# A change to a kernel

A Trainium2 kernel in Tile for eight cores. Each change is traced through the code before it is run; then its result is given, and at the end why.

## The inputs

From the reference program:

~~~python
kernel_name = 'mk_decoder_preln_d1_seqx_r4_60fcab'
~~~

The reference program's inputs, by name, type and shape, before any split over the cores:

~~~text
x: bfloat16 [2, 1024, 256]
ctx_768: bfloat16 [2, 77, 192]
L0_attn_Wq: bfloat16 [256, 256]
L0_attn_Wk: bfloat16 [256, 256]
L0_attn_Wv: bfloat16 [256, 256]
L0_attn_Wo: bfloat16 [256, 256]
L0_attn_last_k_init: bfloat16 [63, 16, 16]
L0_attn_last_v_init: bfloat16 [63, 16, 16]
L0_xattn_w_q: bfloat16 [256, 1024]
L0_xattn_w_k: bfloat16 [192, 1024]
L0_xattn_w_v: bfloat16 [192, 1024]
L0_xattn_w_out: bfloat16 [1024, 256]
L0_xattn_b_out: bfloat16 [256]
L0_ffn_shared_w1: bfloat16 [256, 1024]
L0_ffn_shared_b1: bfloat16 [1024]
L0_ffn_shared_w2: bfloat16 [1024, 256]
L0_ffn_shared_b2: bfloat16 [256]
L0_ffn_router_w: bfloat16 [256, 8]
L0_ffn_router_b: bfloat16 [8]
L0_ffn_exp_w1: bfloat16 [8, 256, 1024]
L0_ffn_exp_b1: bfloat16 [8, 1024]
L0_ffn_exp_w2: bfloat16 [8, 1024, 256]
L0_ffn_exp_b2: bfloat16 [8, 256]
~~~

## The kernel

This version passes the check below. Parts that the changes do not touch are left out, as marked.

~~~python
import concourse.bass as bass
import concourse.tile as tile
from concourse import mybir
from concourse.replica_groups import PhysicalAddress, get_dma_mask_from_physical, logical_to_physical_core_id
F32 = mybir.dt.float32
BF = mybir.dt.bfloat16
FP16 = mybir.dt.float16
I32 = mybir.dt.int32
U32 = mybir.dt.uint32
ET = mybir.EngineType
ACT = mybir.ActivationFunctionType
ALU = mybir.AluOpType
AX = mybir.AxisListType
PSUM = bass.MemoryType.PSUM
NEG = -1e30
def input_shard_spec():
    return {}
def kernel(tc, ins, outs):
    nc = tc.nc
    out = outs[0]
    x_d = ins["x"][:, :, :].flatten_outer_dims()
    with tc.tile_pool(name="cst", bufs=1) as cst, \
         tc.tile_pool(name="wk", bufs=1) as wk, \
         tc.tile_pool(name="rot", bufs=3) as rot:
        ab_cm = tc.tile_pool(name="ab", bufs=1)
        ab = ab_cm.__enter__()
        ones = cst.tile([128, 128], BF, name="ones")
        nc.vector.memset(ones[:], 1.0)
        psum_cm = tc.tile_pool(name="psum", bufs=8, space=PSUM)
        psum = psum_cm.__enter__()
        def bank(name="bk"):
            return psum.tile([128, 512], F32, tag="b", name=name)
        def bankh(name="bh"):
            return psum.tile([128, 1024], BF, tag="b", name=name)
        wrhs = ones[:, 0:1].to_broadcast([128, 512])
        def warm(n):
            wb = bank("wb")
            for _ in range(n):
                nc.tensor.matmul(wb[:], lhsT=ones[:], rhs=wrhs, start=True, stop=True, skip_group_check=True)
        wqkvo = {n: ab.tile([128, 2, 256], BF, name=f"ld{n}") for n in ("Wq", "Wk", "Wv", "Wo")}
        def load_w(eng, n):
            eng.dma_start(out=wqkvo[n][:], in_=ins[f"L0_attn_{n}"][:, :].rearrange("(t p) d -> p t d", p=128))
        load_w(nc.scalar, "Wq")
        load_w(nc.scalar, "Wk")
        kinit = ab.tile([64, 256], BF, name="kinit")
        vinit = ab.tile([128, 256], BF, name="vinit")
        nc.vector.memset(vinit[:], 0.0)
        pid = nc.sync.partition_id()
        xb = ab.tile([128, 2, 256], BF, name="xb")
        nc.sync.dma_start(out=xb[:], in_=x_d[bass.ds(pid * 256, 256), :].rearrange("(t p) d -> p t d", p=128))
        xh = ab.tile([64, 256], BF, name="xh")
# ... lines 52 to 56 left out
        ctx2 = ab.tile([77, 2, 192], BF, name="ctx2")
        nc.sync.dma_start(out=ctx2[:], in_=ins["ctx_768"][:, :, :].rearrange("b s c -> s b c"))
        wk2 = ab.tile([96, 2, 1024], BF, name="wk2")
        wv2 = ab.tile([96, 2, 1024], BF, name="wv2")
        nc.sync.dma_start(out=wk2[:], in_=ins["L0_xattn_w_k"][:, :].rearrange("(k p) o -> p k o", p=96))
        nc.sync.dma_start(out=wv2[:], in_=ins["L0_xattn_w_v"][:, :].rearrange("(k p) o -> p k o", p=96))
        wq2 = ab.tile([128, 2, 1024], BF, name="wq2")
        nc.sync.dma_start(out=wq2[:], in_=ins["L0_xattn_w_q"][:, :].rearrange("(k p) o -> p k o", p=128))
        wo2 = ab.tile([128, 8, 256], BF, name="wo2")
# ... lines 66 to 70 left out
        b1blk = cst.tile([128, 9, 128], BF, name="b1blk")
        b2e = cst.tile([128, 256], BF, name="b2e")
        ident = cst.tile([128, 128], BF, name="ident")
        mhalf = cst.tile([128, 3], F32, name="mhalf")
        shift = ab.tile([128, 128], BF, name="shift")
        maskT = ab.tile([128, 64], BF, name="maskT")
        kinit_p = ab.tile([128, 16, 32], BF, name="kinit_p")
        shf = ab.tile([128, 128], BF, name="shf")
        maskQ = ab.tile([128, 128], BF, name="maskQ")
        VA = ab.tile([128, 4, 16, 17], BF, name="VA")
# ... lines 81 to 93 left out
        fsel = cst.tile([128, 8], F32, name="fsel")
        bsel = cst.tile([128, 8], F32, name="bsel")
        mvA = ab.tile([128, 3, 2], F32, name="mvA")
        rsA = ab.tile([128, 3], F32, name="rsA")
# ... lines 98 to 105 left out
        for n in ("Wq", "Wk"):
            wT[n] = ab.tile([128, 2, 16, 32], BF, name=f"T{n}")
            nc.vector.memset(wT[n][:], 0.0)
        for n in ("Wv", "Wo"):
            wT[n] = ab.tile([128, 2, 256], BF, name=f"T{n}")
        flag = cst.tile([128, 1], F32, name="flag")
        nc.vector.tensor_copy(flag[:], fsel[:, bass.ds(pid_v, 1)])
        bfl = cst.tile([128, 1], F32, name="bfl")
        nc.vector.tensor_copy(bfl[:], bsel[:, bass.ds(pid_v, 1)])
        bigflag = cst.tile([128, 1], F32, name="bigflag")
        nc.vector.tensor_scalar(bigflag[:], flag[:], 1e30, None, op0=ALU.mult)
        nbfl = cst.tile([128, 1], F32, name="nbfl")
        nc.vector.tensor_scalar(nbfl[:], bfl[:], -1.0, 1.0, op0=ALU.mult, op1=ALU.add)
        nc.vector.tensor_scalar(shf[:], shift[:], flag[:], None, op0=ALU.mult)
        def ln_stats(mv, src, np_, name):
            st = rot.tile([128, 6], F32, tag="st", name=f"st_{name}")
            nc.vector.bn_stats(st[0:np_, :], src)
            nc.vector.bn_aggr(mv, st[0:np_, :])
        def ln_eps(rs, var):
            nc.vector.tensor_scalar(rs, var, 1e-5, None, op0=ALU.add)
        def ln_pow(rs):
            nc.gpsimd.tensor_tensor(rs, rs, mhalf[:, 0:1], ALU.pow)
        def ln_apply(dst, src, mu, rs):
            nc.vector.tensor_scalar(dst, src, mu, rs, op0=ALU.subtract, op1=ALU.mult)
        xn = ab.tile([128, 2, 256], BF, name="xn")
        xnh = ab.tile([128, 256], BF, name="xnh")
        nc.vector.memset(xnh[:], 0.0)
        xnT = ab.tile([128, 2, 320], BF, name="xnT")
        stA = [ab.tile([128, 6], F32, name=f"stA{i}") for i in range(3)]
# ... lines 135 to 139 left out
        ln_pow(rsA[:, 0:1])
        nc.vector.tensor_scalar(rsA[:, 1:2], mvA[:, 1, 1:2], 1e-5, bigflag[:], op0=ALU.add, op1=ALU.add)
        ln_pow(rsA[:, 1:2])
        nc.vector.bn_stats(stA[2][:], xb[:, 1, :])
# ... lines 144 to 151 left out
        def w_tr(n):
            pt = bankh(f"pt_{n}")
            for k in range(2):
                for o in range(2):
                    nc.tensor.transpose(pt[:, k * 256 + o * 128:k * 256 + o * 128 + 128],
                                        wqkvo[n][:, o, k * 128:(k + 1) * 128], ident[:])
            if n in ("Wq", "Wk"):
                src = pt[:, 0:512].rearrange("p (k h d) -> p k h d", k=2, d=16)
                if n == "Wq":
                    nc.scalar.activation(wT[n][:, :, :, 0:16], src, ACT.Copy, scale=0.25)
                else:
                    nc.scalar.copy(wT[n][:, :, :, 0:16], src)
            else:
                nc.scalar.copy(wT[n][:].rearrange("p a b -> p (a b)"), pt[:, 0:512])
        pt = bankh("pt_mask")
        for u in range(2):
            nc.tensor.transpose(pt[64 * u:64 * u + 64, 0:128], maskT[:], ident[:])
        nc.scalar.copy(maskQ[:], pt[:, 0:128])
        w_tr("Wq")
        w_tr("Wk")
        def x_tr(t):
            pt = bankh(f"pt_xn{t}")
            ptv = pt[:, 0:256].rearrange("p (k n) -> p k n", k=2)
            for k in range(2):
                nc.tensor.transpose(ptv[:, k, :], xn[:, t, k * 128:(k + 1) * 128], ident[:])
            nc.scalar.copy(xnT[:, :, 64 + 128 * t:192 + 128 * t], ptv)
        def x_trh():
            pt = bankh("pt_xnh")
            ptv = pt[:, 0:256].rearrange("p (k n) -> p k n", k=2)
            for k in range(2):
                nc.tensor.transpose(ptv[:, k, :], xnh[:, k * 128:(k + 1) * 128], ident[:])
            nc.vector.tensor_copy(xnT[:, :, 0:64], ptv[:, :, 0:64])
        QT = ab.tile([128, 4, 256], BF, name="QT")
        KT = ab.tile([128, 4, 320], BF, name="KT")
        V = {}
        def head_w(n, k, i):
            return wT[n][:, k, 4 * i:4 * i + 4, :].rearrange("p a b -> p (a b)")
        def a_q(t):
            pq = bank(f"pq{t}")
            for i in range(4):
                for k in range(2):
                    nc.tensor.matmul(pq[:, 128 * i:128 * i + 128], lhsT=head_w("Wq", k, i),
                                     rhs=xnT[:, k, 64 + 128 * t:192 + 128 * t], start=(k == 0), stop=(k == 1))
            nc.scalar.copy(QT[:, :, 128 * t:128 * t + 128], pq[:].rearrange("p (i n) -> p i n", i=4))
        def a_k(t):
            pk = bank(f"pk{t}")
            for i in range(4):
                for k in range(2):
                    nc.tensor.matmul(pk[:, 128 * i:128 * i + 128], lhsT=head_w("Wk", k, i),
                                     rhs=xnT[:, k, 64 + 128 * t:192 + 128 * t], start=(k == 0), stop=(k == 1))
            dst, src = KT[:, :, 64 + 128 * t:192 + 128 * t], pk[:].rearrange("p (i n) -> p i n", i=4)
            if t == 0:
                nc.vector.tensor_copy(dst, src)
            else:
                nc.scalar.copy(dst, src)
        def a_kh():
            pk = bank("pkh")
            for i in range(4):
                o = pk[:, 64 * i:64 * i + 64]
                for k in range(2):
                    nc.tensor.matmul(o, lhsT=head_w("Wk", k, i), rhs=xnT[:, k, 0:64], start=(k == 0), stop=(k == 1))
                nc.tensor.matmul(o, lhsT=kinit_p[:, 4 * i:4 * i + 4, :].rearrange("p a b -> p (a b)"),
                                 rhs=shf[:, 0:64], start=False, stop=True, skip_group_check=True)
            nc.scalar.copy(KT[:, :, 0:64], pk[:, 0:256].rearrange("p (i n) -> p i n", i=4))
        def a_v(c):
            pv = bank(f"pv{c}")
            for b in (2 * c, 2 * c + 1):
                o = pv[:, (b % 2) * 256:(b % 2) * 256 + 256]
                for k in range(2):
                    nc.tensor.matmul(o, lhsT=xnT[:, k, 64 * b:64 * b + 128], rhs=wT["Wv"][:, k, :],
                                     start=(k == 0), stop=(k == 1 and b > 0))
                if b == 0:
                    nc.tensor.matmul(o, lhsT=shf[:], rhs=vinit[:], start=False, stop=True)
            nc.scalar.copy(VA[:, 2 * c:2 * c + 2, :, 0:16], pv[:].rearrange("p (b h d) -> p b h d", b=2, d=16))
        maskQ4 = maskQ[:].unsqueeze(1).to_broadcast([128, 4, 128])
        maskT8 = maskT[:].unsqueeze(1).to_broadcast([128, 8, 64])
        def a_smask(t, rs=range(4)):
            V.setdefault(("s1", t), [])
            for r in rs:
                bk = bank(f"s1_{t}{r}")
                nc.tensor.matmul(bk[:], lhsT=ident[:], rhs=maskQ4, start=True, stop=True, skip_group_check=True)
                V["s1", t].append(bk)
        def a_scores(t):
            s1 = V["s1", t]
            for i in range(4):
                for u in range(2):
                    b = 2 * t + u
                    for r in range(4):
                        nc.tensor.matmul(s1[r][64 * u:64 * u + 64, 128 * i:128 * i + 128],
                                         lhsT=QT[32 * r:32 * r + 32, i, 64 * b:64 * b + 64],
                                         rhs=KT[32 * r:32 * r + 32, i, 64 * b:64 * b + 128],
                                         start=False, stop=True, skip_group_check=True)
        def a_max(t):
            s1 = V["s1", t]
            negm = ab.tile([128, 4, 4], BF, name=f"negm{t}")
            for r in range(4):
                nc.vector.tensor_reduce(out=negm[:, r, :], in_=s1[r][:].rearrange("p (i k) -> p i k", i=4), axis=AX.X,
                                        op=ALU.max, negate=True)
            V["negm", t] = negm
        def a_pmask(t, rs):
            for r in rs:
                bk = bank(f"s2_{t}{r}")
                nc.tensor.matmul(bk[:], lhsT=ident[:], rhs=maskT8, start=True, stop=True, skip_group_check=True)
                V["s2", t, r] = bk
        def a_probs(t):
            negm = V["negm", t]
            PT = ab.tile([128, 4, 4, 2, 64], BF, name=f"PT{t}")
            s2 = [V["s2", t, r] for r in range(4)]
            for r in range(4):
                for i in range(4):
                    nc.tensor.matmul(s2[r][:, 128 * i:128 * i + 128], lhsT=negm[:, r, i:i + 1].to_broadcast([128, 128]),
                                     rhs=ident[:], start=False, stop=True, skip_group_check=True)
            for i in range(4):
                for u in range(2):
# ... lines 266 to 272 left out
        def a_exp(t):
            for r in range(4):
                nc.scalar.activation(V["PT", t][:, r].rearrange("p i u q -> p (i u q)"), V["s2", t, r][:], ACT.Exp)
        def a_out(t):
            PT = V["PT", t]
            po = bank(f"po{t}")
            pov = po[:, 0:272].rearrange("p (h d) -> p h d", d=17)
            for r in range(4):
                for i in range(4):
                    h = 4 * i + r
                    for u in range(2):
                        nc.tensor.matmul(pov[64 * u:64 * u + 64, h, :], lhsT=PT[:, r, i, u, :], rhs=VA[:, 2 * t + u, h, :],
                                         start=True, stop=True, skip_group_check=True)
            V["pov", t] = pov
        def a_norm(t):
            pov = V["pov", t]
            rc = rot.tile([128, 16], F32, tag="rc", name=f"rc{t}")
            nc.vector.reciprocal(rc[:], pov[:, :, 16])
            ao = ab.tile([128, 16, 16], BF, name=f"ao{t}")
            nc.vector.tensor_tensor(ao[:], pov[:, :, 0:16], rc[:].unsqueeze(2).to_broadcast([128, 16, 16]), ALU.mult)
            V["ao", t] = ao
        def a_tr(t):
            ao = V["ao", t]
            pt = bankh(f"pt_ao{t}")
            aof = ao[:].rearrange("p h d -> p (h d)")
            for k in range(2):
                nc.tensor.transpose(pt[:, k * 128:(k + 1) * 128], aof[:, k * 128:(k + 1) * 128], ident[:])
            aoT = ab.tile([128, 2, 128], BF, name=f"aoT{t}")
            nc.vector.tensor_copy(aoT[:].rearrange("p a b -> p (a b)"), pt[:, 0:256])
            V["aoT", t] = aoT
        def a_res(t):
            py = bank(f"py{t}")
            nc.tensor.matmul(py[:, 0:256], lhsT=ident[:], rhs=xb[:, t, :], start=True, stop=False)
            V["x2", t] = py
        def a_proj(t):
            aoT, py = V["aoT", t], V["x2", t]
            for k in range(2):
                nc.tensor.matmul(py[:, 0:256], lhsT=aoT[:, k, :], rhs=wT["Wo"][:, k, :], start=False, stop=(k == 1))
        def a_keep(t):
            py = V["x2", t]
            x2b = ab.tile([128, 256], F32, name=f"x2b_{t}")
            nc.vector.tensor_tensor(x2b[:], py[:, 0:256], bo_bc[:], ALU.add)
            hi = ab.tile([128, 256], BF, name=f"x2hi_{t}")
            nc.gpsimd.tensor_copy(hi[:], x2b[:])
            lo = ab.tile([128, 256], BF, name=f"x2lo_{t}")
            nc.gpsimd.tensor_tensor(lo[:], x2b[:], hi[:], ALU.subtract)
            V["hl", t] = (hi, lo)
        def ln_s(t, src, tag):
            mv = rot.tile([128, 2], F32, tag="mv", name=f"mv_{tag}{t}")
            rs = rot.tile([128, 1], F32, tag="rs", name=f"rs_{tag}{t}")
            ln_stats(mv[:], src, 128, f"{tag}{t}")
            ln_eps(rs[:], mv[:, 1:2])
            ln_pow(rs[:])
            V["ln", t] = (src, mv, rs)
        def ln_p(t, tag):
            src, mv, rs = V["ln", t]
            xn_ = (wk if tag == "c" else ab).tile([128, 256], BF, name=f"xn{tag}_{t}")
            ln_apply(xn_[:], src, mv[:, 0:1], rs[:])
            V["xn" + tag, t] = xn_
        def ln_b(t, dstT, tag):
            xn_ = V["xn" + tag, t]
            pt = bankh(f"pt_xn{tag}{t}")
            for k in range(2):
                nc.tensor.transpose(pt[:, k * 128:(k + 1) * 128], xn_[:, k * 128:(k + 1) * 128], ident[:])
            nc.scalar.copy(dstT[:, :, 128 * t:128 * t + 128], pt[:, 0:256].rearrange("p (k n) -> p k n", k=2))
        xn2T = ab.tile([128, 2, 256], BF, name="xn2T")
        xn3T = wk.tile([128, 2, 256], BF, name="xn3T")
        ctxs = ab.tile([77, 192], BF, name="ctxs")
        ctxT = ab.tile([96, 2, 128], BF, name="ctxT")
        KT2 = ab.tile([128, 8, 128], BF, name="KT2")
        VA2 = ab.tile([77, 16, 65], BF, name="VA2")
        def ctx_sel():
            nc.gpsimd.memset(ctxT[:], 0.0)
            nc.gpsimd.memset(VA2[:, :, 64:65], 1.0)
            nc.gpsimd.tensor_scalar(ctxs[:], ctx2[:, 0, :], nbfl[0:77, :], None, op0=ALU.mult)
            nc.vector.scalar_tensor_tensor(ctxs[:], ctx2[:, 1, :], bfl[0:77, :], ctxs[:], op0=ALU.mult, op1=ALU.add)
        def ctx_tr():
            pt = bankh("pt_ctx")
            for k in range(2):
                nc.tensor.transpose(pt[0:96, k * 128:k * 128 + 77], ctxs[:, k * 96:(k + 1) * 96], ident[0:77, 0:77])
            nc.scalar.copy(ctxT[:, :, 0:77], pt[0:96, 0:256].rearrange("p (k n) -> p k n", k=2)[:, :, 0:77])
        def ctx_k(jj):
            pk = bank(f"pk2_{jj}")
            for j4 in range(4):
                j = jj * 4 + j4
                for k in range(2):
                    nc.tensor.matmul(pk[:, j4 * 128:(j4 + 1) * 128], lhsT=wk2[:, k, j * 128:(j + 1) * 128], rhs=ctxT[:, k, :],
                                     start=(k == 0), stop=(k == 1))
            nc.scalar.copy(KT2[:, jj * 4:(jj + 1) * 4, :].rearrange("p a b -> p (a b)"), pk[:])
        def ctx_v(jj):
            pv = bank(f"pv2_{jj}")
            for k in range(2):
                nc.tensor.matmul(pv[0:77, :], lhsT=ctxT[:, k, 0:77], rhs=wv2[:, k, jj * 512:(jj + 1) * 512],
                                 start=(k == 0), stop=(k == 1))
            nc.scalar.copy(VA2[:, jj * 8:(jj + 1) * 8, 0:64], pv[0:77, :].rearrange("p (h d) -> p h d", d=64))
        lstrict = cst.tile([128, 128], BF, name="lstrict")
        pat = cst.tile([128, 8, 256], BF, name="pat")
        iota = cst.tile([128, 512], FP16, name="iota")
        iota1 = cst.tile([128, 256], FP16, name="iota1")
        iota8 = cst.tile([128, 8], F32, name="iota8")
        ones8 = cst.tile([128, 8], F32, name="ones8")
        def route_consts():
            nc.gpsimd.affine_select(out=lstrict[:], in_=ones[:], pattern=[[1, 128]], compare_op=ALU.is_gt,
                                    fill=0.0, base=0, channel_multiplier=-1)
            nc.gpsimd.memset(pat[:], 1.0)
            nc.gpsimd.affine_select(out=pat[:], in_=pat[:], pattern=[[-1, 8], [0, 256]], compare_op=ALU.is_equal,
                                    fill=0.0, base=0, channel_multiplier=1)
            nc.gpsimd.iota(iota1[:], pattern=[[1, 256]], base=1, channel_multiplier=0, allow_small_or_imprecise_dtypes=True)
            nc.gpsimd.iota(iota[:], pattern=[[1, 512]], base=1, channel_multiplier=0, allow_small_or_imprecise_dtypes=True)
            nc.gpsimd.iota(iota8[:], pattern=[[1, 8]], base=0, channel_multiplier=0, allow_small_or_imprecise_dtypes=True)
            nc.gpsimd.memset(ones8[:], 1.0)
            nc.gpsimd.memset(euler[:], 2.718281828459045)
        def b_q(t):
            QT2 = ab.tile([128, 8, 128], BF, name=f"QT2_{t}")
            for jj in range(2):
                pq = bank(f"pq2_{t}{jj}")
                for j4 in range(4):
                    j = jj * 4 + j4
                    for k in range(2):
                        nc.tensor.matmul(pq[:, j4 * 128:(j4 + 1) * 128], lhsT=wq2[:, k, j * 128:(j + 1) * 128],
                                         rhs=xn2T[:, k, 128 * t:128 * t + 128], start=(k == 0), stop=(k == 1))
                dst = QT2[:, jj * 4:(jj + 1) * 4, :].rearrange("p a b -> p (a b)")
                if jj == 0 or t == 0:
                    nc.scalar.activation(dst, pq[:], ACT.Copy, scale=0.125)
                else:
                    nc.vector.tensor_scalar(dst, pq[:], 0.125, None, op0=ALU.mult)
            V["QT2", t] = QT2
        def b_scores(t):
            QT2 = V["QT2", t]
            negm = ab.tile([128, 2, 8], BF, name=f"negmx{t}")
# ... lines 403 to 414 left out
        def b_probs(t, jj):
            QT2, negm = V["QT2", t], V["negmx", t]
            if jj == 0:
                V["P2", t] = ab.tile([77, 2, 8, 128], BF, name=f"P2_{t}")
            P2 = V["P2", t]
            for jj in (jj,):
                s2 = [bank(f"x2_{t}{jj}{r}") for r in range(2)]
                for r in range(2):
                    for j4 in range(4):
                        j = jj * 4 + j4
                        nc.tensor.matmul(s2[r][:, j4 * 128:(j4 + 1) * 128], lhsT=negm[:, r, j:j + 1].to_broadcast([128, 128]),
                                         rhs=ident[:], start=(j4 == 0), stop=True, skip_group_check=True)
                for j4 in range(4):
                    j = jj * 4 + j4
# ... lines 429 to 431 left out
                V["x2s", t, jj] = s2
        def b_exp(t, jj, r):
            nc.scalar.activation(V["P2", t][:, r, jj * 4:jj * 4 + 4, :].rearrange("p a b -> p (a b)"),
                                 V["x2s", t, jj][r][0:77, :], ACT.Exp)
        def b_out(t, g):
            P2 = V["P2", t]
            if g == 0:
                V["ao2", t] = ab.tile([128, 16, 64], BF, name=f"ao2_{t}")
                V["ao2T", t] = ab.tile([128, 8, 128], BF, name=f"ao2T_{t}")
            rc2 = ab.tile([128, 4], F32, name=f"rc2_{t}{g}")
            po = bank(f"po2_{t}{g}")
            pov = po[:, 0:260].rearrange("p (h d) -> p h d", d=65)
            for hh in range(4):
                h = 4 * g + hh
                nc.tensor.matmul(pov[:, hh, :], lhsT=P2[:, h % 2, h // 2, :], rhs=VA2[:, h, :], start=True, stop=True,
                                 skip_group_check=True)
            V["po2", t, g] = (pov, rc2)
        def b_norm2(t, gs):
            for g in gs:
                pov, rc2 = V["po2", t, g]
                nc.vector.reciprocal(rc2[:], pov[:, :, 64])
            for g in gs:
                pov, rc2 = V["po2", t, g]
                nc.vector.tensor_tensor(V["ao2", t][:, 4 * g:4 * g + 4, :], pov[:, :, 0:64],
                                        rc2[:].unsqueeze(2).to_broadcast([128, 4, 64]), ALU.mult)
        def b_tr(t, g):
            ao2, ao2T = V["ao2", t], V["ao2T", t]
            ao2f = ao2[:].rearrange("p h d -> p (h d)")
            pt = bankh(f"pt_ao2{t}{g}")
            for j in range(4):
                nc.tensor.transpose(pt[:, j * 128:(j + 1) * 128], ao2f[:, (4 * g + j) * 128:(4 * g + j + 1) * 128], ident[:])
            V["pt2", t, g] = pt
        def b_ev(t, g, eng):
            dst = V["ao2T", t][:, 4 * g:4 * g + 4, :].rearrange("p a b -> p (a b)")
            (nc.scalar.copy if eng == "a" else nc.vector.tensor_copy)(dst, V["pt2", t, g][:, 0:512])
        def b_res(t):
            hi, lo = V["hl", t]
            py = bank(f"py2_{t}")
            nc.tensor.matmul(py[:, 0:256], lhsT=ident[:], rhs=hi[:], start=True, stop=False)
            nc.tensor.matmul(py[:, 0:256], lhsT=ident[:], rhs=lo[:], start=False, stop=False)
            V["x3", t] = py
        def b_proj(t, g):
            ao2T, py = V["ao2T", t], V["x3", t]
            for j in range(4 * g, 4 * g + 4):
                nc.tensor.matmul(py[:, 0:256], lhsT=ao2T[:, j, :], rhs=wo2[:, j, :], start=False, stop=(j == 7))
        acc = [None, None]
        acc_hl = [wk.tile([128, 256], BF, name=f"acc_{n}") for n in ("hi", "lo")]
        def acc_split():
            nc.gpsimd.tensor_copy(acc_hl[0][:], acc[1][:])
            nc.gpsimd.tensor_tensor(acc_hl[1][:], acc[1][:], acc_hl[0][:], ALU.subtract)
        def b_keep(t):
            acc[t] = wk.tile([128, 256], F32, name=f"acc{t}")
            nc.vector.tensor_tensor(acc[t][:], V["x3", t][:, 0:256], sb2_bc[:], ALU.add)
        M = wk.tile([128, 2, 8], BF, name="M")
        O = wk.tile([128, 2, 2, 8], F32, name="O")
        comb = wk.tile([128, 2, 128], BF, name="comb")
        nc.gpsimd.memset(comb[:], 0.0)
        wsel = wk.tile([128, 2, 2], F32, name="wsel")
        def router(t):
            pr = bank(f"pr{t}")
            for k in range(2):
                nc.tensor.matmul(pr[:, 0:8], lhsT=xn3T[:, k, 128 * t:128 * t + 128], rhs=rw[:, k, :], start=(k == 0), stop=(k == 1))
            V["pr", t] = pr
        lgt = wk.tile([128, 2, 8], F32, name="lgt")
        m8t = wk.tile([128, 2, 8], F32, name="m8t")
        ixt = wk.tile([128, 2, 8], U32, name="ixt")
        ixf = wk.tile([128, 2, 2], F32, name="ixf")
        lgm = wk.tile([128, 2, 9], F32, name="lgm")
        pw = wk.tile([128, 2, 9], F32, name="pw")
        euler = cst.tile([128, 18], F32, name="euler")
        def router_max(t):
            nc.vector.tensor_tensor(lgt[:, t, :], V["pr", t][:, 0:8], rb_bc[:], ALU.add)
            nc.vector.max(m8t[:, t, :], lgt[:, t, :])
        def router_idx(t):
            nc.vector.max_index(ixt[:, t, :], m8t[:, t, :], lgt[:, t, :])
            nc.vector.tensor_copy(ixf[:, t, :], ixt[:, t, 0:2])
        def router_sel(t):
            for a in range(2):
                nc.vector.tensor_scalar(O[:, t, a, :], iota8[:], ixf[:, t, a:a + 1], None, op0=ALU.is_equal)
            nc.vector.tensor_tensor(M[:, t, :], O[:, t, 0, :], O[:, t, 1, :], ALU.add)
        def router_exp(t):
            nc.vector.tensor_scalar(lgm[:, t, 0:8], lgt[:, t, :], m8t[:, t, 0:1], None, op0=ALU.subtract)
            nc.vector.tensor_scalar(lgm[:, t, 8:9], m8t[:, t, 1:2], m8t[:, t, 0:1], None, op0=ALU.subtract)
            nc.gpsimd.tensor_tensor(pw[:, t, :], euler[:, 0:9], lgm[:, t, :], ALU.pow)
        def router_w():
            zz = wk.tile([128, 2], F32, name="zz")
            dn = wk.tile([128, 2], F32, name="dn")
            nc.vector.tensor_reduce(out=zz[:], in_=pw[:, :, 0:8], axis=AX.X, op=ALU.add)
            e2 = pw[:, :, 8]
            nc.vector.scalar_tensor_tensor(dn[:], zz[:], 1e-9, e2, op0=ALU.mult, op1=ALU.add)
            nc.vector.tensor_scalar(dn[:], dn[:], 1.0, None, op0=ALU.add)
            nc.vector.reciprocal(wsel[:, :, 0], dn[:])
            nc.vector.tensor_tensor(wsel[:, :, 1], wsel[:, :, 0], e2, ALU.mult)
            for t in range(2):
                ctmp = rot.tile([128, 8], F32, tag="ctmp", name=f"ctmp{t}")
                nc.vector.tensor_scalar(ctmp[:], O[:, t, 0, :], wsel[:, t, 0:1], None, op0=ALU.mult)
                nc.vector.scalar_tensor_tensor(comb[:, t, 0:8], O[:, t, 1, :], wsel[:, t, 1:2], ctmp[:], op0=ALU.mult, op1=ALU.add)
        def bcast_row(name, src, n):
            t = cst.tile([128, n], BF, name=name)
            nc.sync.dma_start(out=t[:], in_=src.partition_broadcast(128))
            return t
        bo_bc = bcast_row("bo_bc", ins["L0_xattn_b_out"][:], 256)
        sb2_bc = bcast_row("sb2_bc", ins["L0_ffn_shared_b2"][:], 256)
        rb_bc = bcast_row("rb_bc", ins["L0_ffn_router_b"][:], 8)
        rw = cst.tile([128, 2, 8], BF, name="rw")
        nc.sync.dma_start(out=rw[:], in_=ins["L0_ffn_router_w"][:, :].rearrange("(k p) e -> p k e", p=128))
        nc.sync.dma_start(out=b1blk[0:8, 0:8, :], in_=ins["L0_ffn_exp_b1"][:, :].rearrange("e (t p) -> t e p", p=128))
        nc.sync.dma_start(out=b1blk[0:8, 8, :], in_=ins["L0_ffn_shared_b1"][:].rearrange("(t p) -> t p", p=128))
        nc.sync.dma_start(out=b2e[0:8, :], in_=ins["L0_ffn_exp_b2"][:, :])
        sw1 = cst.tile([128, 2, 1024], BF, name="sw1")
        sw2 = cst.tile([128, 8, 256], BF, name="sw2")
        nc.sync.dma_start(out=sw1[:], in_=ins["L0_ffn_shared_w1"][:, :].rearrange("(k p) f -> p k f", p=128))
        nc.sync.dma_start(out=sw2[:], in_=ins["L0_ffn_shared_w2"][:, :].rearrange("(k p) f -> p k f", p=128))
        ew1, ew2 = [], []
        for e in range(8):
            a = cst.tile([128, 2, 1024], BF, name=f"ew1_{e}")
            b = cst.tile([128, 8, 256], BF, name=f"ew2_{e}")
            nc.sync.dma_start(out=a[:], in_=ins["L0_ffn_exp_w1"][e, :, :].rearrange("(k p) f -> p k f", p=128))
            nc.sync.dma_start(out=b[:], in_=ins["L0_ffn_exp_w2"][e, :, :].rearrange("(k p) f -> p k f", p=128))
            ew1.append(a)
            ew2.append(b)
        b1T = wk.tile([128, 9, 8], F32, name="b1T")
        gw = wk.tile([128, 1], F32, name="gw")
        def gelu_warm():
            nc.scalar.activation(gw[:], mhalf[:, 0:1], ACT.Gelu)
        def b1_tr():
            pt = bank("pt_b1")
            for e in range(9):
                nc.tensor.matmul(pt[:, 8 * e:8 * e + 8], lhsT=b1blk[:, e, :], rhs=ident[:, 0:8], start=True, stop=True,
                                 skip_group_check=True)
            nc.vector.tensor_copy(b1T[:].rearrange("p e f -> p (e f)"), pt[:, 0:72])
# ... lines 563 to 676 left out
        router_exp(1)
        manual_cm.__exit__(None, None, None)
        psum_cm.__exit__(None, None, None)
        ab_cm.__exit__(None, None, None)
        fw_cm = tc.tile_pool(name="fw", bufs=1, reuse_waits="tile")
        fw = fw_cm.__enter__()
        ps_h_cm = tc.tile_pool(name="ps_h", bufs=4, space=PSUM, reuse_waits="tile")
        ps_h = ps_h_cm.__enter__()
        ps_a_cm = tc.tile_pool(name="ps_a", bufs=1, space=PSUM, reuse_waits="tile")
        ps_a = ps_a_cm.__enter__()
        ps_g_cm = tc.tile_pool(name="ps_g", bufs=2, space=PSUM, reuse_waits="tile")
        ps_g = ps_g_cm.__enter__()
        pacc = ps_a.tile([128, 2, 256], F32, name="pacc")
        py = ps_a.tile([128, 2, 256], F32, name="py")
        mine = fw.tile([128, 512], BF, name="mine")
        yT = fw.tile([128, 2, 768], BF, name="yT")
        PS = fw.tile([128, 2, 2, 512], BF, name="PS")
        PSs = fw.tile([128, 2, 512], BF, name="PSs")
        cntf = fw.tile([128, 8], F32, name="cntf")
        basef = fw.tile([128, 16], F32, name="basef")
        nc.gpsimd.memset(basef[:], 0.0)
        regs = fw.tile([1, 16], I32, name="regs")
        G = [fw.tile([128, 2, 256], BF, name=f"G{g}") for g in range(2)]
        cT = fw.tile([128, 256], BF, name="cT")
        hbs = [fw.tile([128, 2, 256], F32, name=f"hb{i}") for i in range(2)]
        with tc.manual_schedule(engines={ET.PE, ET.Activation, ET.DVE}):
            pe, ac, dv = nc.tensor, nc.scalar, nc.vector
            one = {ET.PE: pe.to_reg(1), ET.Activation: ac.to_reg(1), ET.DVE: dv.to_reg(1)}
            c256, c2 = ac.to_reg(256), ac.to_reg(2)
            p256, p2 = pe.to_reg(256), pe.to_reg(2)
            hS = fw.tile([128, 8, 256], BF, name="hS")
            def shared1(pc):
                ph = ps_h.tile([128, 2, 256], F32, tag="h", name=f"phS{pc}")
                for j in range(2):
                    f = 2 * pc + j
                    for k in range(2):
                        pe.matmul(ph[:, j, :], lhsT=sw1[:, k, f * 128:(f + 1) * 128], rhs=xn3T[:, k, :],
                                  start=(k == 0), stop=(k == 1))
                V["phS", pc] = ph
            def gelu_s(pc, js=range(2)):
                for j in js:
                    f = 2 * pc + j
                    ac.activation(hS[:, f, :], V["phS", pc][:, j, :], ACT.Gelu, bias=b1T[:, 8, f:f + 1])
            for pc in range(3):
                shared1(pc)
                gelu_s(pc)
            misc = ps_g.tile([128, 2, 256], F32, tag="g", name="misc")[:].rearrange("p a b -> p (a b)")
            pe.matmul(misc[:, 0:8], lhsT=lstrict[:], rhs=M[:, 0, :], start=True, stop=True, skip_group_check=True)
            pe.matmul(misc[:, 8:16], lhsT=ones[:], rhs=M[:, 0, :], start=False, stop=True, skip_group_check=True)
            pe.matmul(misc[:, 8:16], lhsT=lstrict[:], rhs=M[:, 1, :], start=False, stop=True, skip_group_check=True)
            for t in range(2):
                pe.matmul(misc[:, 16:24], lhsT=ones[:], rhs=M[:, t, :], start=False, stop=True, skip_group_check=True)
            shared1(3)
            dv.tensor_scalar(regs[:, 0:8], misc[0:1, 16:24], 1.0, None, op0=ALU.max)
            q = fw.tile([128, 2, 8], F32, name="q")
            PE_ = [fw.tile([128, 2, 256], BF, name=f"PE{e}") for e in range(8)]
            for t in range(2):
                dv.scalar_tensor_tensor(q[:, t, :], misc[:, 8 * t:8 * t + 8], 1.0, M[:, t, :], op0=ALU.add, op1=ALU.mult)
            def onehot(eng, e):
                for t in range(2):
                    eng.tensor_scalar(PE_[e][:, t, :], iota1[:], q[:, t, e:e + 1], None, op0=ALU.is_equal)
            onehot(dv, 0)
            dv.tensor_copy(cntf[:], misc[:, 16:24])
            onehot(dv, 1)
            dv.tensor_tensor_scan(basef[:, 1:9], ones8[:], cntf[:], 0.0, op0=ALU.mult, op1=ALU.add)
            onehot(dv, 2)
            dv.tensor_copy(regs[:, 8:16], basef[0:1, 0:8])
            for e in range(3, 6):
                onehot(dv, e)
            for e in range(6, 8):
                onehot(nc.gpsimd, e)
            acc_split()
            def shared2(fs):
                for f in fs:
                    for t in range(2):
                        pe.matmul(pacc[:, t, :], lhsT=hS[:, f, 128 * t:128 * t + 128], rhs=sw2[:, f, :],
                                  start=(t == 0 and f == 0), stop=True, skip_group_check=True)
            shared2(range(0, 4))
            kw = dict(skip_runtime_bounds_check_because="counts of 256 tokens that each pick two experts")
            val = {}
            def load(et, h, lo=0):
                _, vs = nc.values_load_multi_w_load_instructions(regs[0:1, lo + 4 * h:lo + 4 * h + 4], engines=[et],
                                                                 min_val=0 if lo else 1, max_val=512 if lo else 256, **kw)
                for j in range(4):
                    val[et, lo, 4 * h + j] = vs[j]
            def shapes(eng, et, h, lo, d1):
                o = one[et]
                eng.move_shape([eng.shape_register(lo + 4 * h + j) for j in range(4)],
                               [[(o, val[et, 0, 4 * h + j]), d1 or (o, o), (o, o), (o, o)] for j in range(4)])
            for h in range(2):
                load(ET.PE, h)
            for h in range(2):
                shapes(pe, ET.PE, h, 0, None)
                shapes(pe, ET.PE, h, 8, (p256, p2))
            for h in range(2):
                load(ET.Activation, h)
                shapes(ac, ET.Activation, h, 0, (c256, c2))
            for h in range(2):
                shapes(ac, ET.Activation, h, 8, None)
            ss = fw.tile([128, 2, 2], F32, name="ss")
            sp = fw.tile([128, 2, 8], F32, name="sp")
            def slots():
                router_w()
                for t in range(2):
                    dv.tensor_tensor(sp[:, t, :], q[:, t, :], basef[:, 0:8], ALU.add)
                for t in range(2):
                    for a in range(2):
                        junk = rot.tile([128, 8], F32, tag="junk", name=f"junk{t}{a}")
                        dv.scalar_tensor_tensor(junk[:], O[:, t, a, :], 1.0, sp[:, t, :], op0=ALU.mult, op1=ALU.mult,
                                                accum_out=ss[:, t, a:a + 1])
            def slots_hot(t):
                for a in range(2):
                    dv.tensor_scalar(PS[:, t, a, :], iota[:], ss[:, t, a:a + 1], wsel[:, t, a:a + 1],
                                     op0=ALU.is_equal, op1=ALU.mult)
                dv.tensor_tensor(PSs[:, t, :], PS[:, t, 0, :], PS[:, t, 1, :], ALU.add)
            for h in range(2):
                load(ET.DVE, h, 8)
            for h in range(2):
                load(ET.DVE, h)
                shapes(dv, ET.DVE, h, 0, None)
            dv.memset(py[:], 0.0)
            slots()
            hTs = {}
            xg = {}
            def gather(e):
                r1 = pe.shape_register(e)
                pg = ps_g.tile([128, 2, 256], F32, tag="g", name=f"pg{e}")
                for d in range(2):
                    for t in range(2):
                        pe.matmul(pg[:, d, :].shape_from_register(r1), lhsT=V["xnc", t][:, d * 128:(d + 1) * 128],
                                  rhs=PE_[e][:, t, :].shape_from_register(r1), start=(d == 0 and t == 0), stop=True,
                                  skip_group_check=True)
                xg[e] = rot.tile([128, 2, 256], BF, tag="xg", name=f"xg{e}")
                rb = ac.shape_register(e)
                ac.activation(xg[e][:].shape_from_register(rb), pg[:].shape_from_register(rb), ACT.Copy)
            def mm1(e):
                r1, r2 = pe.shape_register(e), pe.shape_register(8 + e)
                ra, ra1, rv = ac.shape_register(e), ac.shape_register(8 + e), dv.shape_register(e)
                hT = rot.tile([128, 8, 256], BF, tag="hT", name=f"hT{e}")
                hTs[e] = hT
                hb = hbs[e % 2]
                for pc in range(4):
                    how = "p"
                    ph = ps_h.tile([128, 2, 256], F32, tag="h", name=f"ph{e}_{pc}")
                    if how == "p":
                        pe.matmul(ph[:].shape_from_register(r2), lhsT=b1blk[:, e, :],
                                  rhs=pat[:, 2 * pc:2 * pc + 2, :].shape_from_register(r2), start=True, stop=True,
                                  skip_group_check=True)
                    fs = (2 * pc, 2 * pc + 1)
                    for j, f in enumerate(fs):
                        for k in range(2):
                            pe.matmul(ph[:, j, :].shape_from_register(r1), lhsT=ew1[e][:, k, f * 128:(f + 1) * 128],
                                      rhs=xg[e][:, k, :].shape_from_register(r1), start=(k == 0 and how != "p"), stop=True,
                                      skip_group_check=True)
                    if how == "a":
                        for j, f in enumerate(fs):
                            ac.activation(hT[:, f, :].shape_from_register(ra1), ph[:, j, :].shape_from_register(ra1), ACT.Gelu,
                                          bias=b1T[:, e, f:f + 1])
                        continue
                    src = ph
                    if how == "v":
                        src = hb
                        for j, f in enumerate(fs):
                            dv.tensor_scalar(hb[:, j, :].shape_from_register(rv), ph[:, j, :].shape_from_register(rv),
                                             b1T[:, e, f:f + 1], None, op0=ALU.add)
                    ac.activation(hT[:, 2 * pc:2 * pc + 2, :].shape_from_register(ra), src[:].shape_from_register(ra), ACT.Gelu)
            def mm2(e, dst, d):
                r1 = pe.shape_register(e)
                for f in range(8):
                    pe.matmul(dst.shape_from_register(r1), lhsT=ew2[e][:, f, d * 128:(d + 1) * 128],
                              rhs=hTs[e][:, f, :].shape_from_register(r1), start=(f == 0), stop=True,
                              skip_group_check=True)
            def keep(eng, e, src, d=slice(0, 2)):
                et = ET.DVE if eng is dv else ET.Activation
                (dv.tensor_copy if eng is dv else ac.copy)(yT[:, d, bass.ds(val[et, 8, e], 256)], src)
            def combine(g):
                pG = ps_h.tile([128, 2, 256], F32, tag="h", name=f"pG{g}")
                for s_ in range(2):
                    st = 2 * g + s_
                    for t in range(2):
                        pe.matmul(pG[:, s_, 128 * t:128 * t + 128], lhsT=PSs[:, t, st * 128:(st + 1) * 128],
                                  rhs=ident[:], start=(s_ == 0 and t == 0), stop=True, skip_group_check=True)
                ac.copy(G[g][:], pG[:])
            def bias2():
                miscT = ps_h.tile([128, 2, 256], BF, tag="h", name="miscT")
                for t in range(2):
                    pe.transpose(miscT[:, 0, 128 * t:128 * t + 128], comb[:, t, :], ident[:])
                dv.tensor_copy(cT[:], miscT[:, 0, :])
            gelu_s(3, (0,))
            gather(0)
            gelu_s(3, (1,))
            gather(1)
            mm1(0)
            for h in range(2):
                load(ET.Activation, h, 8)
            shared2(range(4, 8))
            for e in range(1, 8):
                if e < 7:
                    gather(e + 1)
                    mm1(e)
                if e == 4:
                    bias2()
                if e == 7:
                    combine(0)
                    combine(1)
                for d in range(2):
                    mm2(e - 1, py[:, d, :], d)
                keep(ac if e in (1, 2) else dv, e - 1, py[:])
                if e < 3:
                    slots_hot(e - 1)
                if e == 6:
                    acc2 = fw.tile([128, 256], F32, name="acc2")
                    for t in range(2):
                        pe.matmul(pacc[:, t, :], lhsT=cT[:, 128 * t:128 * t + 128], rhs=b2e[:], start=False, stop=True,
                                  skip_group_check=True)
                    for i in range(2):
                        pe.matmul(pacc[:, 1, :], lhsT=ident[:], rhs=acc_hl[i][:], start=False, stop=True, skip_group_check=True)
                    dv.tensor_tensor(acc2[:], pacc[:, 0, :], acc[0][:], ALU.add)
            mm1(7)
            ysl = [fw.tile([128, 256], BF, name=f"ysl{st}") for st in range(4)]
            pf = ps_h.tile([128, 256], F32, tag="h", name="pf")
            def slot_tr(st):
                pt = ps_g.tile([128, 256], BF, tag="g", name=f"ptr{st}")
                for d in range(2):
                    pe.transpose(pt[:, d * 128:(d + 1) * 128], yT[:, d, st * 128:(st + 1) * 128], ident[:])
                (ac.copy if st == 3 else dv.tensor_copy)(ysl[st][:], pt[:])
            def scatter(st, t):
                pe.matmul((pf[:], pacc[:, 1, :])[t], lhsT=G[st // 2][:, st % 2, 128 * t:128 * t + 128], rhs=ysl[st][:],
                          start=(st == 0 and t == 0), stop=True, skip_group_check=True)
            slot_tr(0)
            slot_tr(1)
            for d in range(2):
                mm2(7, py[:, d, :], d)
                keep((dv, ac)[d], 7, py[:, d, :], d)
            for t in range(2):
                scatter(0, t)
            slot_tr(2)
            slot_tr(3)
            for t in range(2):
                scatter(1, t)
            for st in range(2, 4):
                for t in range(2):
                    scatter(st, t)
            dv.tensor_tensor(mine[:, 0:256], pf[:], acc2[:], ALU.add)
            ac.copy(mine[:, 256:512], pacc[:, 1, :])
        ps_g_cm.__exit__(None, None, None)
        ps_a_cm.__exit__(None, None, None)
        ps_h_cm.__exit__(None, None, None)
        every = fw.tile([128, 8, 512], BF, name="every")
        o = out[:, :, :].flatten_outer_dims()
        groups = [(1, 4), (4, 6), (6, 8)]
        with tc.collective(replica_groups=[list(range(8))], shared_outs=[every[:]], sems=3) as cc:
            for arm in tc.SwitchCoreId([ET.Pool, ET.SP], n=128):
                rank = arm.logical % 8
                phys = [logical_to_physical_core_id(arm.logical - rank + r, arm.node_id_4) for r in range(8)]
                mask = [get_dma_mask_from_physical(p, phys[0]) if r else 0 for r, p in enumerate(phys)]
                if rank:
                    pa = PhysicalAddress.from_phys(phys[0], node_id=arm.node_id_4)
                    (sem,) = [cc.sems[i] for i, (a, b) in enumerate(groups) if a <= rank < b]
                    for t in range(2):
                        h = slice(256 * t, 256 * t + 256)
                        cc.remote_dma(every[:, rank, h], mine[:, h], remote_sem=sem, pid=pa.pnc, routing_id=pa.rid,
                                      dma_engine_mask=mask[rank])
                else:
                    nc.sync.dma_start(out=o[0:256, :].rearrange("(t p) d -> p t d", p=128),
                                      in_=mine[:].rearrange("p (t d) -> p t d", d=256))
                    cc.wait_entry_barrier(synchronizes=[every[:]])
                    for sem, (a, b) in zip(cc.sems, groups):
                        cc.wait_inc(sem, 2 * sum(bin(m).count("1") for m in mask[a:b]), acquire=[every[:, a:b, :]])
                        nc.sync.dma_start(out=o[256 * a:256 * b, :].rearrange("(r t p) d -> p (r t) d", r=b - a, p=128),
                                          in_=every[:, a:b, :].rearrange("p r (t d) -> p (r t) d", d=256))
        fw_cm.__exit__(None, None, None)
~~~

## The check

Each version is built for the chip and then run in the instruction-level simulator with its race detector on. The run must end, and the outputs must be finite and agree with the reference within bounds. A version can fail by a data race, a semaphore race, a deadlock, NaN or inf, wrong values, a read of memory that it has not written, or a refusal by the build. The simulator fills memory that was never written with NaN and refuses most reads of bytes that still belong to an earlier tile. Tile gives a tile its slot at its first write; tiles of one tag take their slots in the order in which the code first writes them, while other ready work may be reordered; a deadlock over slots is found when the kernel is built.

## Change 1, to the kernel above

~~~diff
--- before.py
+++ after.py
@@ -905,9 +905,10 @@
                           start=(st == 0 and t == 0), stop=True, skip_group_check=True)
             slot_tr(0)
             slot_tr(1)
-            for d in range(2):
-                mm2(7, py[:, d, :], d)
-                keep((dv, ac)[d], 7, py[:, d, :], d)
+            p7 = ps_h.tile([128, 256], F32, tag="h", name="p7")
+            for d, dst in enumerate((p7[:], py[:, 1, :])):
+                mm2(7, dst, d)
+                keep((dv, ac)[d], 7, dst, d)
             for t in range(2):
                 scatter(0, t)
             slot_tr(2)
@@ -924,25 +925,23 @@
         ps_h_cm.__exit__(None, None, None)
         every = fw.tile([128, 8, 512], BF, name="every")
         o = out[:, :, :].flatten_outer_dims()
-        groups = [(1, 4), (4, 6), (6, 8)]
-        with tc.collective(replica_groups=[list(range(8))], shared_outs=[every[:]], sems=3) as cc:
-            for arm in tc.SwitchCoreId([ET.Pool, ET.SP], n=128):
+        groups = [(1, 2), (4, 6), (2, 4), (6, 8)]
+        with tc.collective(replica_groups=[list(range(8))], shared_outs=[every[:]], sems=4) as cc:
+            for arm in tc.SwitchCoreId([ET.Pool, ET.SP, ET.Activation], n=128):
                 rank = arm.logical % 8
                 phys = [logical_to_physical_core_id(arm.logical - rank + r, arm.node_id_4) for r in range(8)]
                 mask = [get_dma_mask_from_physical(p, phys[0]) if r else 0 for r, p in enumerate(phys)]
                 if rank:
                     pa = PhysicalAddress.from_phys(phys[0], node_id=arm.node_id_4)
                     (sem,) = [cc.sems[i] for i, (a, b) in enumerate(groups) if a <= rank < b]
-                    for t in range(2):
-                        h = slice(256 * t, 256 * t + 256)
-                        cc.remote_dma(every[:, rank, h], mine[:, h], remote_sem=sem, pid=pa.pnc, routing_id=pa.rid,
-                                      dma_engine_mask=mask[rank])
+                    cc.remote_dma(every[:, rank, :], mine[:], remote_sem=sem, pid=pa.pnc, routing_id=pa.rid,
+                                  dma_engine_mask=mask[rank])
                 else:
                     nc.sync.dma_start(out=o[0:256, :].rearrange("(t p) d -> p t d", p=128),
                                       in_=mine[:].rearrange("p (t d) -> p t d", d=256))
                     cc.wait_entry_barrier(synchronizes=[every[:]])
                     for sem, (a, b) in zip(cc.sems, groups):
-                        cc.wait_inc(sem, 2 * sum(bin(m).count("1") for m in mask[a:b]), acquire=[every[:, a:b, :]])
-                        nc.sync.dma_start(out=o[256 * a:256 * b, :].rearrange("(r t p) d -> p (r t) d", r=b - a, p=128),
+                        cc.wait_inc(sem, sum(bin(m).count("1") for m in mask[a:b]), acquire=[every[:, a:b, :]])
+                        (nc.sync if a < 4 else nc.scalar).dma_start(out=o[256 * a:256 * b, :].rearrange("(r t p) d -> p (r t) d", r=b - a, p=128),
                                           in_=every[:, a:b, :].rearrange("p r (t d) -> p (r t) d", d=256))
         fw_cm.__exit__(None, None, None)
~~~

### Trace

1. The diff by hunk.
 - Hunk 1: a new PSUM tile `p7`, `[128, 256]` F32, pool `ps_h`, tag `"h"` (4 slots). Expert 7's d=0 product goes to `p7[:]` instead of `py[:, 0, :]`; d=1 stays in `py[:, 1, :]`. `keep` reads the same two destinations.
 - Hunk 2a: `groups` becomes (1,2), (4,6), (2,4), (6,8); `sems=4`; `ET.Activation` joins the switch.
 - Hunk 2b: one `remote_dma` of `mine[:]` (512 columns) per sending rank instead of two halves.
 - Hunk 2c: the wait count loses its factor 2; output DMAs with `a >= 4` go on `nc.scalar`.

2. Slots of tag "h". Is a slot available for `p7`? The last first writes before it are `pG0` and `pG1` (at e == 7), then `ph7_0` to `ph7_3`. Those four take the four slots in turn. `p7` is created after `pf`, but the first write of `p7` is in `mm2(7, ...)`, while `pf` is first written in `scatter(0, 0)`, later. So `p7` is the fifth and takes the slot that a `ph7_*` tile frees, once its Gelu `ac.activation(hT[...], src[:]...)` has run. `pf` takes the next. `mm2(7)` needs all of `hTs[7]` for its f loop anyway, so those Gelu reads precede it. No instruction needed for that release waits on `p7`. The slot question closes without a cycle. The pool still holds 4 banks, so no PSUM growth.

3. Operand legality. `p7[:]` is 1 KiB per partition, inside one bank, F32, written by PE and read by DVE; `py[:, 1, :]` is read by ACT. Both have the 2-D `[128, 256]` form that `py[:, d, :]` had. The destinations now lie in different banks, so the DVE read of `p7` and the PE writes of `py` no longer share a bank. That part is sound.

4. Who writes the bytes of `p7` before `keep` reads them? `mm2` runs, for f = 0 to 7,
 `pe.matmul(dst.shape_from_register(r1), ...)` with `r1 = pe.shape_register(7)`.
 That register was set by `shapes(pe, ET.PE, h, 0, None)`: per partition, the first pair is `(o, val[et, 0, 4 * h + j])` and the others are `(o, o)`. For h=1, j=3 the value is the count of expert 7, loaded from `regs[0:1, 4:8]` with `max_val=256`. So f=0 writes columns 0 to n7−1 (start set), and f=1 to 7 add onto the same n7 columns. Columns n7 to 255 get nothing.

5. How large is n7? `regs[:, 0:8]` comes from `misc[0:1, 16:24]`, the column sums of `M`, floored at 1. There are 256 tokens with two experts each, so the eight counts sum to 512, a mean of 64. n7 = 256 would need every token to pick expert 7. For drawn inputs, n7 is well below 256 on at least some of eight cores. Taking n7 = 64 as an example, columns 64 to 255 of `p7` are unwritten.

6. What does the reader take? `keep(dv, 7, p7[:], 0)` becomes
 `dv.tensor_copy(yT[:, 0, bass.ds(val[ET.DVE, 8, 7], 256)], p7[:])`.
 The source is a plain `p7[:]` with no `shape_from_register`: all 256 columns. With n7 = 64, 192 columns of it were never written under the name `p7`. The other PSUM readers behind register-shaped writes cut their source: `pg[:].shape_from_register(rb)` and `src[:].shape_from_register(ra)`. `keep` does not.

7. Could something else cover these columns? For `py` there is `dv.memset(py[:], 0.0)` ahead of `slots()`, which covers both halves; later experts overwrite part of it, always under the name `py`. There is no memset of `p7`. The matmul with `start` does not fill them either: the Trainium skill's PSUM page says `first_mm` clears only bits, while bytes of the region that the matmul does not write keep their old data. So columns n7 to 255 still hold what the earlier tag "h" tile, a `ph7_*`, left.

8. Does it matter that those columns are unused? Expert 7 starts at base7 = 512 − n7 when all counts are at least one, so columns n7 onward land in `yT` from 512 on, and `slot_tr` reads only 0 to 511. The stale values therefore would not alter the outputs. The check, however, refuses the read itself, because the bytes still belong to an earlier tile. Harmless values do not close this finding.

9. The d=1 half: `py[:, 1, :]` is fully covered by the memset, and `keep` for expert 6 reads `py` before `mm2(7)` overwrites it. This half closes.

10. Exchange, senders. Ranks 1; 4, 5; 2, 3; 6, 7 each fall in exactly one group, so `(sem,) = [...]` unpacks one value and four semaphores match `sems=4`. Each sends `mine[:]`, `[128, 512]`, to `every[:, rank, :]`, the same shape.

11. Exchange, receiver. Formerly two DMAs per rank each raised the count by the mask's bits; now one does, and the factor 2 is gone, so waits match: for (4,6), bits(mask[4]) + bits(mask[5]). Output rows: (1,2) 256–511, (4,6) 1024–1535, (2,4) 512–1023, (6,8) 1536–2047, plus 0–255: all 2048, disjoint. With r=1 the rearrange gives `[128, 2, 256]` on both sides. The two scalar-queue DMAs read slices acquired by `acquire=[every[:, a:b, :]]`, and `ET.Activation` is in the switch. The queue on which `wait_inc` is placed is not printed; nothing printed shows a fault here.

12. Weighing. The exchange rewrite balances by count. The fault is in hunk 1 and is met earlier: DVE copies all 256 columns of `p7` while PE wrote only n7. It occurs on every schedule for every n7 below 256, and it is a read of another tile's leftovers rather than a race, since slot release and the matmul-to-copy dependency order the accesses. The forecast is a refused read at `keep(dv, 7, p7[:], 0)`.

Verdict before the run: it reads memory that it has not written, or goes out of bounds (chance of passing: 4 in 100).

### Result

The version read memory that it had not written, or went out of bounds.

~~~text
concourse.bass_interp.WorkerFailure: Worker process crashed during simulation: 1 (exit code 1), 2 (exit code 1), 3 (exit code 1), 4 (exit code 1), 5 (exit code 1), 6 (exit code 1), 7 (exit code 1), 8 (exit code 1)
Worker 1 raised RuntimeError: Attempt to read data for psum tensor p7_1864 (id: 141) accessed memory that's potentially conflicting with
- phS0_1207 (line 709, id: 90)
- ph6_2_1756 (line 820, id: 130)
~~~

## Trying a fix

Steps 6 to 8 found it: Worker 1's message names `p7_1864` as the tile read, while `phS0_1207` (line 709) and `ph6_2_1756` (line 820) are earlier tag "h" tiles. All columns of `p7` need a write; a memset, as for `py`, supplies it and keeps the separate bank.

~~~diff
--- before.py
+++ after.py
@@ -907,4 +907,5 @@
             slot_tr(1)
             p7 = ps_h.tile([128, 256], F32, tag="h", name="p7")
+            dv.memset(p7[:], 0.0)
             for d, dst in enumerate((p7[:], py[:, 1, :])):
                 mm2(7, dst, d)
~~~

The memset owns all 256 columns before `keep` copies them; `mm2` then overwrites and accumulates the counted ones. It is now the first write of `p7`, on DVE, and waits only for an earlier tag "h" reader, none of which needs `p7`, so no cycle forms. PSUM gains no bank. The remaining risk is the exchange, never reached so far: four semaphores, the ACT arm and the halved counts. These balance on paper. Chance of passing: 87 in 100.

The patched version passed the check.

The run confirms that the full-width memset ends the refused read and that the exchange passes with it; no run tested that hunk alone, and the patched version was not run on a chip. The patch gives the copy defined bytes and so satisfies the check; by the code the outputs are the same without it, because the columns it zeroes go unused. "waits only for an earlier tag "h" reader" is false: the memset also queues on DVE behind the `ysl[0]` and `ysl[1]` copies, so `mm2(7, p7[:], 0)` now waits for them too.

## Why change 1 failed

The rule is the checker's: most reads of bytes still held by another tile are refused, whether or not the values are used. Before the change, `dv.memset(py[:], 0.0)` protected the full-width copy, under the name read. By the code, with the Trainium skill's PSUM page saying that unwritten bytes keep their old data, a chip would read stale values that go unused: only the checker objects (not run on a chip).

The trace in hindsight. The forecast was right. Steps 4 and 6 decided it. Step 7 is false in "still hold what the earlier tag "h" tile, a `ph7_*`, left": in the first half a `ph7_*` writes the same n7 columns as `p7`, so it owns none of the rest; older tiles of the slot do. Step 2's "take the four slots in turn" is a guess: strict rotation would put `ph6_2` with `phS3`, not `phS0`. Step 8's harmless tail holds, also for a count of zero, where the tail starts at `yT` column 513. Step 11's doubt about `wait_inc` is not settled by the failure; by default `wait_inc` executes nothing and holds no engine, and this core's later reads and writes of the acquired slices wait for the count. The patched version keeps that exchange and passes.

To carry over. When a result moves from a zeroed accumulator to a fresh PSUM tile, compare the runtime width of the matmul writes with the full width of the copy that reads it; columns outside the written shape belong to earlier tiles of the slot or were never written, and the checker refuses such a copy's read of an earlier tile's bytes even if their values go unused.
